# A change to a kernel

A Trainium2 kernel in Tile for eight cores. Each change is traced through the code before it is run; then its result is given, and at the end why.

## The inputs

From the reference program:

~~~python
kernel_name = 'mk_seq_postln_d1_jaxref_r8_28d2cb'
~~~

The reference program's inputs, by name, type and shape, before any split over the cores:

~~~text
L0_attn_x: bfloat16 [4, 1024, 128]
L0_attn_W_Q: bfloat16 [128, 128]
L0_attn_W_K: bfloat16 [128, 128]
L0_attn_W_V: bfloat16 [128, 128]
L0_attn_W_O: bfloat16 [128, 128]
L0_ffn_Wg: bfloat16 [128, 8]
L0_ffn_bg: bfloat16 [8]
L0_ffn_W1: bfloat16 [8, 128, 512]
L0_ffn_b1: bfloat16 [8, 512]
L0_ffn_W2: bfloat16 [8, 512, 128]
L0_ffn_b2: bfloat16 [8, 128]
~~~

## The kernel

This version passes the check below. Lines that stand in the diff are not repeated here, as marked.

~~~python
import numpy as np
from contextlib import ExitStack
from concourse import bass, mybir
from concourse.masks import make_identity
BF = mybir.dt.bfloat16
F32 = mybir.dt.float32
A = mybir.AluOpType
F = mybir.ActivationFunctionType
AX = mybir.AxisListType
B, S, D, H, DK, E, HID = 4, 1024, 128, 16, 8, 8, 512
NQ = 512
SC = 1.0 / float(np.sqrt(8.0))
def input_shard_spec():
    return {"L0_attn_x": (("core_a", "core_b"), None, None)}
def _bf16(a):
    import ml_dtypes
    return np.ascontiguousarray(a.astype(np.float32)).astype(ml_dtypes.bfloat16)
def _tables():
    theta = 1.0 / 10000.0 ** (np.arange(0, DK, 2, dtype=np.float32) / DK)
    ang = np.arange(S, dtype=np.float32)[None, :] * theta.astype(np.float32)[:, None]
    cos, sin = np.cos(ang), np.sin(ang)
    cos8 = np.concatenate([cos, cos], 0)
    sin8 = np.concatenate([-sin, sin], 0)
# ... lines 24 to 79 stand in the diff
        nc.sync.dma_start(w1[:], ins["L0_ffn_W1"][:, :, :].rearrange("e f h -> f e h"))
        w1r0 = cp.tile([128, E, HID], BF, name="w1r0")
        nc.sync.dma_start(w1r0[:], ins["L0_ffn_W1"][:, 0, :].partition_broadcast(128))
        w2 = cp.tile([128, E, 4, D], BF, name="w2")
# ... lines 84 to 142 stand in the diff
            for t in range(4):
                tt = 4 * h + t
# ... lines 145 to 151 stand in the diff
                    j = 2 * jp + jj
                    nc.tensor.matmul(sc[:, jj, co:co + n],
# ... lines 154 to 355 stand in the diff
            nc.scalar.activation(hT[:], ps[:], F.Gelu_apprx_tanh)
# ... lines 357 to 363 stand in the diff
            for m in range(2):
# ... lines 365 to 388 stand in the diff
~~~

## The check

Each version is built for the chip and then run in the instruction-level simulator with its race detector on. The run must end, and the outputs must be finite and agree with the reference within bounds. A version can fail by a data race, a semaphore race, a deadlock, NaN or inf, wrong values, a read of memory that it has not written, or a refusal by the build. The simulator fills memory that was never written with NaN and refuses most reads of bytes that still belong to an earlier tile. Tile gives a tile its slot at its first write; tiles of one tag take their slots in the order in which the code first writes them, while other ready work may be reordered; a deadlock over slots is found when the kernel is built.

## Change 1, to the kernel above

~~~diff
--- before.py
+++ after.py
@@ -24,56 +24,68 @@
     ktab = np.tile(np.concatenate([cos8, cos8, sin8, sin8], 0), (4, 1))
     qfull = np.tile(np.concatenate([cos8, sin8, cos8, sin8], 0), (4, 1))
     per = np.zeros((2, 128, NQ + 64), np.float32)
+    rowid = np.zeros((2, 128, 4), np.float32)
     for p in range(2):
         q = np.arange(NQ)
         rows = 4 * (q // 2) + 2 * p + q % 2
-        per[p, :, :NQ] = qfull[:, rows]
-        per[p, :, NQ:] = rows[None, :64] >= np.arange(128)[:, None]
-    return _bf16(ktab), _bf16(per)
+        per[p, :, :256] = qfull[:, rows[:256]]
+        per[p, :, 256:320] = rows[None, :64] >= np.arange(128)[:, None]
+        per[p, :, 320:] = qfull[:, rows[256:]]
+        rowid[p] = rows.reshape(4, 128).T
+    return _bf16(ktab), _bf16(per), rowid
 class K:
     pass
 def kernel(tc, ins, outs):
     nc = tc.nc
     x = ins["L0_attn_x"]
     out = outs[0]
-    ktab_np, per_np = _tables()
+    ktab_np, per_np, rowid_np = _tables()
     ktab_d = nc.inline_tensor(ktab_np, name="ktab")
     per_d = nc.inline_tensor(per_np, name="pertab")
+    rowid_d = nc.inline_tensor(rowid_np, name="rowidtab")
     st = ExitStack()
     with st:
         cp = st.enter_context(tc.sbuf_pool(name="const", bufs=1))
         wp = st.enter_context(tc.sbuf_pool(name="work", bufs=3))
-        pp = st.enter_context(tc.psum_pool(name="ps", bufs=3))
         pa = st.enter_context(tc.psum_pool(name="pacc", bufs=2))
+        att = ExitStack()
+        pp = att.enter_context(tc.psum_pool(name="ps", bufs=3))
+        cache = {}
         def acc_tile(shape, dt, name):
             return pa.tile(shape, dt, name=name, tag="acc")
+        def ct(shape, dt, name):
+            if name not in cache:
+                cache[name] = cp.tile(shape, dt, name=name)
+            return cache[name]
         wqk = cp.tile([128, 2, D], BF, name="wqk")
         xk = cp.tile([128, 8, D], BF, name="xk")
         xkv = x[0].rearrange("(t s) d -> s t d", s=128)
+        nc.sync.dma_start(xk[:, 0:4, :], xkv[:, 0:4, :])
         nc.scalar.dma_start(wqk[:, 0, :], ins["L0_attn_W_Q"][:, :])
-        nc.sync.dma_start(xk[:, 0:4, :], xkv[:, 0:4, :])
         nc.scalar.dma_start(wqk[:, 1, :], ins["L0_attn_W_K"][:, :])
-        pid_pe = nc.tensor.partition_id()
-        par_pe = pid_pe % 2
         pid = nc.sync.partition_id()
         par = pid % 2
+        par_pe = nc.tensor.partition_id() % 2
+        ktab = cp.tile([128, S], BF, name="ktabs")
         per = cp.tile([128, NQ + 64], BF, name="per")
-        nc.sync.dma_start(per[:], per_d[bass.ds(par, 1), :, :].rearrange("o a b -> (o a) b"))
-        ktab = cp.tile([128, S], BF, name="ktabs")
+        nc.sync.dma_start(per[:, 0:320], per_d[bass.ds(par, 1), :, 0:320].rearrange("o a b -> (o a) b"))
         nc.scalar.dma_start(ktab[:, 0:512], ktab_d[:, 0:512])
         wv = cp.tile([128, D], BF, name="wv")
-        nc.scalar.dma_start(wv[:], ins["L0_attn_W_V"][:, :])
+        nc.sync.dma_start(wv[:], ins["L0_attn_W_V"][:, :])
         nc.sync.dma_start(xk[:, 4:8, :], xkv[:, 4:8, :])
         nc.sync.dma_start(ktab[:, 512:1024], ktab_d[:, 512:1024])
+        nc.sync.dma_start(per[:, 320:576], per_d[bass.ds(par, 1), :, 320:576].rearrange("o a b -> (o a) b"))
         wo = cp.tile([128, D], BF, name="wo")
         nc.sync.dma_start(wo[:], ins["L0_attn_W_O"][:, :])
         xq = cp.tile([128, 2, 2, D], BF, name="xq")
         xv = x[0].rearrange("(h k p m) d -> p k h (m d)", h=2, p=2, m=2)
         nc.sync.dma_start(xq[:].rearrange("k h m d -> k h (m d)"), xv[bass.ds(par, 1)].rearrange("o k h f -> (o k) h f"))
+        rowid = cp.tile([128, 4], F32, name="rowid")
+        nc.sync.dma_start(rowid[:], rowid_d[bass.ds(par, 1)].rearrange("o a b -> (o a) b"))
         wg = cp.tile([128, E], BF, name="wg")
         nc.sync.dma_start(wg[:], ins["L0_ffn_Wg"][:, :])
-        bg = cp.tile([1, E], BF, name="bg")
-        nc.sync.dma_start(bg[:], ins["L0_ffn_bg"][:][None, :])
+        wgr0 = cp.tile([128, E], BF, name="wgr0")
+        nc.sync.dma_start(wgr0[:], ins["L0_ffn_Wg"][0:1, :].rearrange("a b -> (a b)").partition_broadcast(128))
         b2 = cp.tile([E, D], BF, name="b2")
         nc.sync.dma_start(b2[:], ins["L0_ffn_b2"][:, :])
         w1 = cp.tile([128, E, HID], BF, name="w1")
@@ -84,59 +96,75 @@
         nc.sync.dma_start(w2[:], ins["L0_ffn_W2"][:, :, :].rearrange("e (c h) f -> h e c f", h=128))
         ident = cp.tile([128, 128], BF, name="ident")
         make_identity(nc, ident[:])
-        pq = cp.tile([128, H, 2, 2, 8], BF, name="pq")
-        pk = cp.tile([128, H, 2, 2, 8], BF, name="pk")
-        idv = ident[:].rearrange("d (h e) -> d h e", e=8)
-        for r in range(2):
-            nc.vector.tensor_copy(pq[:, :, r, 0, :], idv)
-            nc.vector.tensor_copy(pq[:, :, r, 1, 0:4], idv[:, :, 4:8])
-            nc.vector.tensor_copy(pq[:, :, r, 1, 4:8], idv[:, :, 0:4])
-            nc.vector.tensor_copy(pk[:, :, 0, r, :], idv)
-            nc.vector.tensor_copy(pk[:, :, 1, r, 0:4], idv[:, :, 4:8])
-            nc.vector.tensor_copy(pk[:, :, 1, r, 4:8], idv[:, :, 0:4])
         va = cp.tile([128, 8, H, 9], BF, name="va")
         nc.gpsimd.memset(va[:, :, :, 8], 1.0)
         odd_bufs = []
-        for i in range(8):
-            ob = cp.tile([128, 2, 4, 128], BF, name=f"odd{i}")
+        for g in range(4):
+            ob = cp.tile([128, 4, 2, 128], BF, name=f"odd{g}")
             nc.gpsimd.memset(ob[:, :, :, 0:64], 0.0)
             odd_bufs.append(ob)
-        ones1 = cp.tile([1, 128], BF, name="ones1")
-        nc.gpsimd.memset(ones1[:], 1.0)
+        onec = cp.tile([128, 1], BF, name="onec")
+        nc.gpsimd.memset(onec[:], 1.0)
         mhalf = cp.tile([128, 2], F32, name="mhalf")
         nc.gpsimd.memset(mhalf[:], -0.5)
         iot = cp.tile([128, 2, E], F32, name="iot")
         nc.gpsimd.iota(iot[:], pattern=[[0, 2], [1, E]], base=0, channel_multiplier=0, allow_small_or_imprecise_dtypes=True)
-        mask = per[:, NQ:]
-        wqp = cp.tile([128, 512], BF, name="wqp")
-        wkp = cp.tile([128, 512], BF, name="wkp")
-        wps = pp.tile([128, 2, 512], F32, name="wps", tag="sc")
-        nc.tensor.matmul(wps[:, 0, :], lhsT=wqk[:, 0, :], rhs=pq[:].rearrange("d h a b e -> d (h a b e)"), start=True, stop=True)
-        nc.tensor.matmul(wps[:, 1, :], lhsT=wqk[:, 1, :], rhs=pk[:].rearrange("d h a b e -> d (h a b e)"), start=True, stop=True)
-        nc.scalar.copy(wqp[:], wps[:, 0, :])
-        nc.scalar.copy(wkp[:], wps[:, 1, :])
+        mask = per[:, 256:320]
+        x1h, x1l = [], []
+        for part in range(2):
+            th = cp.tile([128, 2, 128], BF, name=f"x1h{part}")
+            nc.gpsimd.memset(th[:, :, 0:1], 1.0)
+            tl = cp.tile([128, 2, 128], BF, name=f"x1l{part}")
+            nc.gpsimd.memset(tl[:, :, 0:1], 0.0)
+            x1h.append(th)
+            x1l.append(tl)
+        wgd = cp.tile([128, E], F32, name="wgd")
+        wgh = cp.tile([128, E], BF, name="wgh")
+        wgl = cp.tile([128, E], BF, name="wgl")
+        nc.gpsimd.tensor_tensor(wgd[:], wg[:], wgr0[:], op=A.subtract)
+        nc.gpsimd.tensor_copy(wgh[:], wgd[:])
+        nc.gpsimd.tensor_tensor(wgl[:], wgd[:], wgh[:], op=A.subtract)
+        nc.gpsimd.dma_start(wgh[0:1], ins["L0_ffn_bg"][:][None, :])
+        pq = cp.tile([128, H, 2, 2, 8], BF, name="pq")
+        pk = cp.tile([128, H, 2, 2, 8], BF, name="pk")
+        idv = ident[:].rearrange("d (h e) -> d h e", e=8)
+        wqp = cp.tile([128, 2, 512], BF, name="wqp")
         xT = cp.tile([128, S], BF, name="xT")
+        wvT = cp.tile([128, 128], BF, name="wvT")
+        woT = cp.tile([128, 128], BF, name="woT")
+        q2 = cp.tile([128, 4, NQ], BF, name="q2")
+        k2 = cp.tile([128, 4, S], BF, name="k2")
+        xTq = xT[:].rearrange("d (k p m) -> d k p m", p=2, m=2)
+        def pad_weights():
+            for r in range(2):
+                nc.vector.tensor_copy(pq[:, :, r, 0, :], idv)
+                nc.vector.tensor_copy(pq[:, :, r, 1, 0:4], idv[:, :, 4:8])
+                nc.vector.tensor_copy(pq[:, :, r, 1, 4:8], idv[:, :, 0:4])
+            for r in range(2):
+                nc.vector.tensor_copy(pk[:, :, 0, r, :], idv)
+                nc.vector.tensor_copy(pk[:, :, 1, r, 0:4], idv[:, :, 4:8])
+                nc.vector.tensor_copy(pk[:, :, 1, r, 4:8], idv[:, :, 0:4])
+            wps = pp.tile([128, 2, 512], F32, name="wps", tag="sc")
+            nc.tensor.matmul(wps[:, 0, :], lhsT=wqk[:, 0, :], rhs=pq[:].rearrange("d h a b e -> d (h a b e)"), start=True, stop=True)
+            nc.tensor.matmul(wps[:, 1, :], lhsT=wqk[:, 1, :], rhs=pk[:].rearrange("d h a b e -> d (h a b e)"), start=True, stop=True)
+            nc.scalar.copy(wqp[:, :, 0:128], wps[:, :, 0:128])
+            nc.scalar.copy(wqp[:, :, 128:512], wps[:, :, 128:512])
         def xtrans(h):
             ps = acc_tile([128, 4, 128], BF, "xT_ps")
             for t in range(4):
                 nc.tensor.transpose(ps[:, t, :], xk[:, 4 * h + t, :], ident[:])
             nc.vector.tensor_copy(xT[:, h * 512:(h + 1) * 512], ps[:].rearrange("d t s -> d (t s)"))
-        wvT = cp.tile([128, 128], BF, name="wvT")
-        woT = cp.tile([128, 128], BF, name="woT")
         def wtrans(dst, src):
             ps = acc_tile([128, 128], BF, "wt_ps")
             nc.tensor.transpose(ps[:], src[:], ident[:])
             nc.vector.tensor_copy(dst[:], ps[:])
-        q2 = cp.tile([128, 4, NQ], BF, name="q2")
-        k2 = cp.tile([128, 4, S], BF, name="k2")
-        xTq = xT[:].rearrange("d (k p m) -> d k p m", p=2, m=2)
         def project(g, h):
             ps = pp.tile([128, 2, 512], F32, name="pj", tag="sc")
-            nc.tensor.matmul(ps[:, 0, 0:256].rearrange("p (k o m) -> p k o m", o=1, m=2), lhsT=wqp[:, g * 128:(g + 1) * 128],
+            nc.tensor.matmul(ps[:, 0, 0:256].rearrange("p (k o m) -> p k o m", o=1, m=2), lhsT=wqp[:, 0, g * 128:(g + 1) * 128],
                              rhs=xTq[:, 128 * h:128 * h + 128, bass.ds(par_pe, 1), :],
                              start=True, stop=True)
-            nc.tensor.matmul(ps[:, 1, :], lhsT=wkp[:, g * 128:(g + 1) * 128], rhs=xT[:, h * 512:(h + 1) * 512], start=True, stop=True)
-            nc.vector.tensor_tensor(q2[:, g, h * 256:(h + 1) * 256], ps[:, 0, 0:256], per[:, h * 256:(h + 1) * 256], op=A.mult)
+            nc.tensor.matmul(ps[:, 1, :], lhsT=wqp[:, 1, g * 128:(g + 1) * 128], rhs=xT[:, h * 512:(h + 1) * 512], start=True, stop=True)
+            nc.vector.tensor_tensor(q2[:, g, h * 256:(h + 1) * 256], ps[:, 0, 0:256], per[:, h * 320:h * 320 + 256], op=A.mult)
             nc.vector.tensor_tensor(k2[:, g, h * 512:(h + 1) * 512], ps[:, 1, :], ktab[:, h * 512:(h + 1) * 512], op=A.mult)
         def vproj(h):
             ps = acc_tile([128, 4, 128], F32, "pv")
@@ -145,7 +173,25 @@
                 nc.tensor.matmul(ps[:, t, :], lhsT=xT[:, tt * 128:(tt + 1) * 128], rhs=wvT[:], start=True, stop=True)
             nc.vector.tensor_copy(va[:, 4 * h:4 * h + 4, :, 0:8], ps[:].rearrange("s t (h e) -> s t h e", e=8))
         o = cp.tile([128, 4, 128], BF, name="o")
-        def scores(g, jp, pieces):
+        rz = cp.tile([128, 2, 2, H], F32, name="rz")
+        class Acc:
+            def __init__(self, part):
+                self.t = None
+                self.part = part
+            def pv(self, lhsT, t, c, h):
+                first = self.t is None
+                if first:
+                    self.t = acc_tile([128, 2, H, 9], F32, f"acc{self.part}")
+                nc.tensor.matmul(self.t[:, c, h, :], lhsT=lhsT, rhs=va[:, t, h, :],
+                                 start=first, stop=True, skip_group_check=True)
+            def normalize(self):
+                part = self.part
+                nc.vector.reciprocal(rz[:, part], self.t[:, :, :, 8])
+                nc.vector.tensor_tensor(o[:, 2 * part:2 * part + 2, :].rearrange("p c (j e) -> p c j e", e=8),
+                                        self.t[:, :, :, 0:8],
+                                        rz[:, part].unsqueeze(3).broadcast_to([128, 2, H, 8]), op=A.mult)
+        def unit(acc, g, jp, pieces, masked):
+            base = 2 * acc.part
             sc = pp.tile([128, 2, 512], F32, name="sc", tag="sc")
             for (t, co, qo, n) in pieces:
                 for jj in range(2):
@@ -154,202 +200,188 @@
                                      lhsT=k2[32 * j:32 * j + 32, g, t * 128:(t + 1) * 128],
                                      rhs=q2[32 * j:32 * j + 32, g, qo:qo + n],
                                      start=True, stop=True)
-            return sc
-        def expo(sc, pt, masked):
+            pt = wp.tile([128, 2, 512], BF, name="pt", bufs=6)
             nc.scalar.activation(pt[:], sc[:], F.Exp, scale=SC)
             if masked:
                 v = pt[:].rearrange("p j (a b) -> p j a b", b=128)[:, :, 0:4:3, 0:64]
                 mv = mask.rearrange("p (a b c) -> p a b c", a=1, b=1).broadcast_to([128, 2, 2, 64])
                 nc.vector.tensor_tensor(v, v, mv, op=A.mult)
-        class Acc:
-            def __init__(self, part):
-                self.t = acc_tile([128, 2, H, 9], F32, f"acc{part}")
-                self.first = True
-            def pv(self, lhsT, t, c, h):
-                nc.tensor.matmul(self.t[:, c, h, :], lhsT=lhsT, rhs=va[:, t, h, :],
-                                 start=self.first, stop=True, skip_group_check=True)
-                self.first = False
-        def unit(acc, g, jp, pieces, masked, base):
-            sc = scores(g, jp, pieces)
-            pt = wp.tile([128, 2, 512], BF, name="pt", bufs=5)
-            expo(sc, pt, masked)
             def fin():
                 for (t, co, qo, n) in pieces:
                     for c in range(n // 128):
                         for jj in range(2):
                             acc.pv(pt[:, jj, co + c * 128:co + c * 128 + 128], t, qo // 128 + c - base, 4 * g + 2 * jp + jj)
             return fin
-        def odd_unit(acc, g, jp):
-            sc = scores(g, jp, [(2 * i + 1, 64 * i, 64 * (2 * i + 1), 64) for i in range(4)])
-            pt = odd_bufs[2 * g + jp]
+        def odd_unit(acc, g):
+            part = acc.part
+            sc = pp.tile([128, 2, 512], F32, name="sco", tag="sc")
+            for i in range(2):
+                t = 4 * part + 2 * i + 1
+                for j in range(4):
+                    nc.tensor.matmul(sc[:, 0, j * 128 + 64 * i:j * 128 + 64 * i + 64],
+                                     lhsT=k2[32 * j:32 * j + 32, g, t * 128:(t + 1) * 128],
+                                     rhs=q2[32 * j:32 * j + 32, g, 64 * t:64 * t + 64],
+                                     start=True, stop=True)
+            pt = odd_bufs[g]
             v = pt[:, :, :, 64:128]
-            nc.scalar.activation(v, sc[:, :, 0:256].rearrange("p j (a b) -> p j a b", b=64), F.Exp, scale=SC)
-            mv = mask.rearrange("p (a b c) -> p a b c", a=1, b=1).broadcast_to([128, 2, 4, 64])
+            nc.scalar.activation(v, sc[:, 0, :].rearrange("p (j i c) -> p j i c", j=4, i=2), F.Exp, scale=SC)
+            mv = mask.rearrange("p (a b c) -> p a b c", a=1, b=1).broadcast_to([128, 4, 2, 64])
             nc.vector.tensor_tensor(v, v, mv, op=A.mult)
             def fin():
-                odd_pv(acc, g, jp, 0)
+                for i in range(2):
+                    for j in range(4):
+                        acc.pv(pt[:, j, i, :], 4 * part + 2 * i + 1, i, 4 * g + j)
             return fin
-        def odd_pv(acc, g, jp, part):
-            pt = odd_bufs[2 * g + jp]
-            for i in range(2 * part, 2 * part + 2):
-                for jj in range(2):
-                    acc.pv(pt[:, jj, i, :], 2 * i + 1, i - 2 * part, 4 * g + 2 * jp + jj)
-        rz = cp.tile([128, 2, 2, H], F32, name="rz")
-        def normalize(acc, part):
-            nc.vector.reciprocal(rz[:, part], acc.t[:, :, :, 8])
-            nc.vector.tensor_tensor(o[:, 2 * part:2 * part + 2, :].rearrange("p c (j e) -> p c j e", e=8),
-                                    acc.t[:, :, :, 0:8],
-                                    rz[:, part].unsqueeze(3).broadcast_to([128, 2, H, 8]), op=A.mult)
         UA = [(0, 0, 0, 256), (1, 256, 128, 128), (2, 384, 128, 128)]
         UB = [[(0, 0, 256, 256), (1, 256, 256, 256)],
               [(2, 0, 256, 256), (3, 256, 256, 256)],
               [(4, 0, 256, 256), (5, 256, 384, 128), (6, 384, 384, 128)]]
-        xtrans(0)
-        project(0, 0)
         pend = []
-        def push(f, lag=1):
+        def push(f, lag=2):
             pend.append(f)
             while len(pend) > lag:
                 pend.pop(0)()
-        accA = None
-        steps = []
-        for g in range(4):
-            steps += [("ua", g, 0), ("pb", g), ("ua", g, 1), ("pa", g + 1), ("odd", g, 0), ("odd", g, 1)]
-        for s_ in steps:
-            if s_[0] == "ua":
-                if accA is None:
-                    wtrans(wvT, wv)
-                    vproj(0)
-                    accA = Acc(0)
-                push(unit(accA, s_[1], s_[2], UA, True, 0))
-            elif s_[0] == "odd":
-                push(odd_unit(accA, s_[1], s_[2]))
-            elif s_[0] == "pb":
-                if s_[1] == 0:
-                    xtrans(1)
-                project(s_[1], 1)
-                if s_[1] == 0:
-                    vproj(1)
-                    wtrans(woT, wo)
-            elif s_[0] == "pa" and s_[1] < 4:
-                project(s_[1], 0)
-        push(lambda: normalize(accA, 0))
+        accA, accB = Acc(0), Acc(1)
+        ET = mybir.EngineType
+        with tc.manual_schedule(engines={ET.PE, ET.DVE, ET.Activation}):
+            pad_weights()
+            xtrans(0)
+            project(0, 0)
+            push(unit(accA, 0, 0, UA, True))
+            push(unit(accA, 0, 1, UA, True))
+            wtrans(wvT, wv)
+            vproj(0)
+            project(1, 0)
+            push(odd_unit(accA, 0))
+            push(unit(accA, 1, 0, UA, True))
+            push(unit(accA, 1, 1, UA, True))
+            project(2, 0)
+            push(odd_unit(accA, 1))
+            push(unit(accA, 2, 0, UA, True))
+            xtrans(1)
+            push(unit(accA, 2, 1, UA, True))
+            project(3, 0)
+            push(odd_unit(accA, 2))
+            push(unit(accA, 3, 0, UA, True))
+            vproj(1)
+            push(unit(accA, 3, 1, UA, True))
+            project(0, 1)
+            push(odd_unit(accA, 3))
+        def prep_w1():
+            nc.gpsimd.tensor_tensor(w1[:], w1[:], w1r0[:], op=A.subtract)
+            nc.gpsimd.dma_start(w1[0:1], ins["L0_ffn_b1"][:, :][None, :, :])
+        prep_w1()
         T = [K(), K()]
-        def layernorm(src, dst, nm):
-            stt = cp.tile([128, 2, 6], F32, name=f"st{nm}")
-            mv = cp.tile([128, 2, 2], F32, name=f"mv{nm}")
-            rs = cp.tile([128, 2], F32, name=f"rs{nm}")
+        def lnstats(src, nm):
+            stt = ct([128, 2, 6], F32, f"st{nm}")
+            mv = ct([128, 2, 2], F32, f"mv{nm}")
+            rs = ct([128, 2], F32, f"rs{nm}")
             for m in range(2):
                 nc.vector.bn_stats(stt[:, m, :], src[:, m, :])
             for m in range(2):
                 nc.vector.bn_aggr(mv[:, m, :], stt[:, m, :])
             nc.vector.tensor_scalar(rs[:], mv[:, :, 1], 1e-5, None, op0=A.add)
             nc.gpsimd.tensor_tensor(rs[:], rs[:], mhalf[:], op=A.pow)
-            for m in range(2):
-                nc.vector.tensor_scalar(dst[:, m, :], src[:, m, :], mv[:, m, 0:1], rs[:, m:m + 1], op0=A.subtract, op1=A.mult)
+            return mv, rs
         def post(part):
             k = T[part]
             n = str(part)
             oT_ps = acc_tile([128, 2, 128], BF, "oT_ps")
             for c in range(2):
                 nc.tensor.transpose(oT_ps[:, c, :], o[:, 2 * part + c, :], ident[:])
-            oT = cp.tile([128, 256], BF, name="oT" + n)
+            oT = ct([128, 256], BF, "oT" + n)
             nc.vector.tensor_copy(oT[:], oT_ps[:].rearrange("p c q -> p (c q)"))
             oTv = oT[:].rearrange("e (k m) -> e m k", m=2)
             y_ps = acc_tile([128, 2, 128], F32, "y_ps")
             for m in range(2):
                 nc.tensor.matmul(y_ps[:, m, :], lhsT=oTv[:, m, :], rhs=woT[:], start=True, stop=True)
-            xr = cp.tile([128, 2, 128], F32, name="xr" + n)
+            xr = ct([128, 2, 128], F32, "xr" + n)
             nc.vector.tensor_tensor(xr[:], y_ps[:], xq[:, part], op=A.add)
-            k.x1 = cp.tile([128, 2, 128], F32, name="x1" + n)
-            layernorm(xr, k.x1, "a" + n)
-            x1h = cp.tile([128, 2, 128], BF, name="x1h" + n)
-            nc.vector.tensor_copy(x1h[:], k.x1[:])
-            x1l = cp.tile([128, 2, 128], BF, name="x1l" + n)
-            nc.vector.tensor_tensor(x1l[:], k.x1[:], x1h[:], op=A.subtract)
+            mv, rs = lnstats(xr, "a" + n)
+            xh, xl = x1h[part], x1l[part]
+            for m in range(2):
+                nc.vector.tensor_scalar(xh[:, m, 1:128], xr[:, m, 1:128], mv[:, m, 0:1], rs[:, m:m + 1], op0=A.subtract, op1=A.mult)
             xT_ps = acc_tile([128, 2, 2, 128], BF, "xlT_ps")
             for m in range(2):
-                nc.tensor.transpose(xT_ps[:, 0, m, :], x1h[:, m, :], ident[:])
-            for m in range(2):
-                nc.tensor.transpose(xT_ps[:, 1, m, :], x1l[:, m, :], ident[:])
-            k.xf = cp.tile([128, 2, 128], BF, name="xf" + n)
-            xhl = cp.tile([128, 2, 2, 128], BF, name="xhl" + n)
-            nc.vector.tensor_copy(xhl[:], xT_ps[:])
-            nc.gpsimd.tensor_copy(k.xf[:], xhl[:, 0])
-            nc.gpsimd.memset(k.xf[0:1], 1.0)
+                nc.tensor.transpose(xT_ps[:, 0, m, :], xh[:, m, :], ident[:])
+            k.x1 = ct([128, 2, 128], F32, "x1" + n)
+            for m in range(2):
+                nc.vector.tensor_scalar(k.x1[:, m, :], xr[:, m, :], mv[:, m, 0:1], rs[:, m:m + 1], op0=A.subtract, op1=A.mult)
+            nc.vector.tensor_tensor(xl[:, :, 1:128], k.x1[:, :, 1:128], xh[:, :, 1:128], op=A.subtract)
+            for m in range(2):
+                nc.tensor.transpose(xT_ps[:, 1, m, :], xl[:, m, :], ident[:])
+            k.xf = ct([128, 2, 2, 128], BF, "xf" + n)
+            nc.vector.tensor_copy(k.xf[:], xT_ps[:])
             lg_ps = acc_tile([128, 2, E], F32, "lg_ps")
             for m in range(2):
-                nc.tensor.matmul(lg_ps[:, m, :], lhsT=xhl[:, 0, m, :], rhs=wg[:], start=True, stop=False)
-                nc.tensor.matmul(lg_ps[:, m, :], lhsT=xhl[:, 1, m, :], rhs=wg[:], start=False, stop=False)
-                nc.tensor.matmul(lg_ps[:, m, :], lhsT=ones1[:], rhs=bg[:], start=False, stop=True)
-            lg = cp.tile([128, 2, E], F32, name="lg" + n)
+                nc.tensor.matmul(lg_ps[:, m, :], lhsT=k.xf[:, 0, m, :], rhs=wgh[:], start=True, stop=False)
+                nc.tensor.matmul(lg_ps[:, m, :], lhsT=k.xf[:, 0, m, :], rhs=wgl[:], start=False, stop=False)
+                nc.tensor.matmul(lg_ps[:, m, :], lhsT=k.xf[:, 1, m, :], rhs=wgh[:], start=False, stop=True)
+            lg = ct([128, 2, E], F32, "lg" + n)
             nc.vector.tensor_copy(lg[:], lg_ps[:])
-            mx = cp.tile([128, 2, 8], F32, name="mx" + n)
-            ix = cp.tile([128, 2, 8], mybir.dt.uint32, name="ix" + n)
+            mx = ct([128, 2, 8], F32, "mx" + n)
+            ix = ct([128, 2, 8], mybir.dt.uint32, "ix" + n)
             for m in range(2):
                 nc.vector.max(mx[:, m, :], lg[:, m, :])
+            ex = ct([128, 2, E], F32, "exl" + n)
+            th = ct([128, 2, E], F32, "th" + n)
+            nc.vector.tensor_tensor(ex[:], lg[:], mx[:, :, 0:1].broadcast_to([128, 2, E]), op=A.subtract)
+            nc.scalar.activation(th[:], ex[:], F.Tanh, scale=0.5)
+            for m in range(2):
                 nc.vector.max_index(ix[:, m, :], mx[:, m, :], lg[:, m, :])
-            ixf = cp.tile([128, 2, 2], F32, name="ixf" + n)
+            ixf = ct([128, 2, 2], F32, "ixf" + n)
             nc.vector.tensor_copy(ixf[:], ix[:, :, 0:2])
-            ex = cp.tile([128, 2, E], F32, name="exl" + n)
-            nc.vector.tensor_tensor(ex[:], lg[:], mx[:, :, 0:1].broadcast_to([128, 2, E]), op=A.subtract)
-            nc.scalar.activation(ex[:], ex[:], F.Exp)
-            m0 = cp.tile([128, 2, E], F32, name="m0" + n)
-            m1 = cp.tile([128, 2, E], F32, name="m1" + n)
+            m0 = ct([128, 2, E], F32, "m0" + n)
+            m1 = ct([128, 2, E], F32, "m1" + n)
             nc.vector.tensor_tensor(m0[:], iot[:], ixf[:, :, 0:1].broadcast_to([128, 2, E]), op=A.is_equal)
             nc.vector.tensor_tensor(m1[:], iot[:], ixf[:, :, 1:2].broadcast_to([128, 2, E]), op=A.is_equal)
             nc.vector.tensor_tensor(m0[:], m0[:], m1[:], op=A.add)
+            nc.vector.tensor_scalar(ex[:], th[:], -1.0, 1.0, op0=A.mult, op1=A.add)
+            nc.vector.reciprocal(ex[:], ex[:])
+            nc.vector.scalar_tensor_tensor(ex[:], th[:], 1.0, ex[:], op0=A.add, op1=A.mult)
             nc.vector.tensor_tensor(m0[:], m0[:], ex[:], op=A.mult)
-            sm = cp.tile([128, 2, 2], F32, name="sm" + n)
+            sm = ct([128, 2, 2], F32, "sm" + n)
             nc.vector.tensor_reduce(sm[:, 0, :], ex[:], op=A.add, axis=AX.X)
             nc.vector.tensor_reduce(sm[:, 1, :], m0[:], op=A.add, axis=AX.X)
-            den = cp.tile([128, 2], F32, name="den" + n)
+            den = ct([128, 2], F32, "den" + n)
             nc.vector.scalar_tensor_tensor(den[:], sm[:, 0, :], 1e-8, sm[:, 1, :], op0=A.mult, op1=A.add)
             nc.vector.reciprocal(den[:], den[:])
-            k.sel = cp.tile([128, 2, E], F32, name="sel" + n)
+            k.sel = ct([128, 2, E], F32, "sel" + n)
             nc.vector.tensor_tensor(k.sel[:], m0[:], den[:].unsqueeze(2).broadcast_to([128, 2, E]), op=A.mult)
-            selb = cp.tile([128, 2, E], BF, name="selb" + n)
+            selb = ct([128, 2, E], BF, "selb" + n)
             nc.vector.tensor_copy(selb[:], k.sel[:])
             sT_ps = acc_tile([E, 2, 128], BF, "sT_ps")
             for m in range(2):
                 nc.tensor.transpose(sT_ps[:, m, :], selb[:, m, :], ident[:])
-            sT = cp.tile([E, 2, 128], BF, name="sT" + n)
+            sT = ct([E, 2, 128], BF, "sT" + n)
             nc.vector.tensor_copy(sT[:], sT_ps[:])
             bb_ps = acc_tile([128, 2, 128], F32, "bb_ps")
             for m in range(2):
                 nc.tensor.matmul(bb_ps[:, m, :], lhsT=sT[:, m, :], rhs=b2[:], start=True, stop=True)
-            k.ac = cp.tile([128, 2, 128], F32, name="ac" + n)
+            k.ac = ct([128, 2, 128], F32, "ac" + n)
             nc.vector.tensor_tensor(k.ac[:], bb_ps[:], k.x1[:], op=A.add)
-        def prep_w1():
-            nc.gpsimd.tensor_tensor(w1[:], w1[:], w1r0[:], op=A.subtract)
-            nc.gpsimd.dma_start(w1[0:1], ins["L0_ffn_b1"][:, :][None, :, :])
-        accB = [None]
         nu = 0
         for g in range(4):
             for jp in range(2):
                 for ui, u in enumerate(UB):
-                    if accB[0] is None:
-                        push(lambda: None, lag=0)
-                        accB[0] = Acc(1)
-                    f = unit(accB[0], g, jp, u, ui == 2, 2)
-                    if ui == 2:
-                        def f2(f=f, g=g, jp=jp):
-                            f()
-                            odd_pv(accB[0], g, jp, 1)
-                        push(f2)
-                    else:
-                        push(f)
+                    push(unit(accB, g, jp, u, ui == 2))
                     nu += 1
                     if nu == 2:
+                        accA.normalize()
+                        wtrans(woT, wo)
+                    if nu == 4:
                         post(0)
-                    if nu == 3:
-                        prep_w1()
-        push(lambda: normalize(accB[0], 1), lag=0)
+                    if jp == 0 and ui == 2 and g < 3:
+                        project(g + 1, 1)
+            push(odd_unit(accB, g))
+        push(accB.normalize, lag=0)
+        att.close()
+        ph = st.enter_context(tc.psum_pool(name="phid", bufs=2, reuse_waits="tile"))
         every = cp.tile([128, 2, 8, 256], BF, name="every")
         ov = out[:, :, :].rearrange("b (h k p m) d -> h k b (p m d)", h=2, p=2, m=2)
         def w1_mm(part, e):
-            xf2 = T[part].xf[:].rearrange("f m k -> f (m k)")
-            ps = pp.tile([128, 4, 256], F32, name="hps", tag="sc")
+            xf2 = T[part].xf[:, 0].rearrange("f m k -> f (m k)")
+            ps = ph.tile([128, 4, 256], F32, name="hps", tag="hps")
             for c in range(4):
                 nc.tensor.matmul(ps[:, c, :], lhsT=w1[:, e, c * 128:(c + 1) * 128], rhs=xf2, start=True, stop=True)
             hT = wp.tile([128, 4, 256], BF, name="hT", bufs=4)
@@ -357,7 +389,7 @@
             return hT
         def w2_mm(part, e, hT):
             k = T[part]
-            yo = acc_tile([128, 2, 128], F32, "yo")
+            yo = ph.tile([128, 2, 128], F32, name="yo", tag="yo")
             for m in range(2):
                 for c in range(4):
                     nc.tensor.matmul(yo[:, m, :], lhsT=hT[:, c, m * 128:(m + 1) * 128], rhs=w2[:, e, c, :], start=(c == 0), stop=(c == 3))
@@ -365,24 +397,72 @@
                 nc.vector.scalar_tensor_tensor(k.ac[:, m, :], yo[:, m, :], k.sel[:, m, e:e + 1], k.ac[:, m, :], op0=A.mult, op1=A.add)
         def finish(part):
             fin = cp.tile([128, 2, 128], BF, name=f"fin{part}")
-            layernorm(T[part].ac, fin, f"b{part}")
+            src = T[part].ac
+            mv, rs = lnstats(src, f"b{part}")
+            for m in range(2):
+                nc.vector.tensor_scalar(fin[:, m, :], src[:, m, :], mv[:, m, 0:1], rs[:, m:m + 1], op0=A.subtract, op1=A.mult)
             with tc.collective(replica_groups=[list(range(8))], shared_outs=[every[:, part]], sems=1) as cc:
                 (recv,) = cc.sems
                 cc.remote_dma_broadcast_einops(every[:, part], fin[:].rearrange("p m d -> p (m d)"), remote_sem=recv, repeat="R p f -> S p R f")
                 cc.wait_inc(recv, 16, acquire=[every[:, part]])
             nc.sync.dma_start(ov[part], every[:, part].rearrange("k (b p) f -> k b (p f)", p=2))
-        pend2 = []
-        for part in range(2):
+        def slow_attention():
+            kid = ct([128, S], F32, "kid")
+            nc.gpsimd.iota(kid[:], pattern=[[1, S]], base=0, channel_multiplier=0, allow_small_or_imprecise_dtypes=True)
+            mb = ct([128, S], F32, "mb")
+            ssb = ct([128, S], F32, "ssb")
+            pb = ct([128, S], BF, "pb")
+            ptb = ct([128, 8, 128], BF, "ptb")
+            nm = ct([128, 1], F32, "nm")
+            rr = ct([128, 1], F32, "rr")
+            for c in range(4):
+                n = 256 * (c + 1)
+                nc.vector.tensor_scalar(mb[:, :n], kid[:, :n], rowid[:, c:c + 1], -3.0e38, op0=A.is_gt, op1=A.mult)
+                for h in range(H):
+                    g, j = h // 4, h % 4
+                    for k0 in range(0, n, 512):
+                        w = min(512, n - k0)
+                        sps = acc_tile([128, 512], F32, "s_ps")
+                        nc.tensor.matmul(sps[:, :w], lhsT=q2[32 * j:32 * j + 32, g, c * 128:(c + 1) * 128],
+                                         rhs=k2[32 * j:32 * j + 32, g, k0:k0 + w], start=True, stop=True)
+                        nc.vector.tensor_tensor(ssb[:, k0:k0 + w], sps[:, :w], mb[:, k0:k0 + w], op=A.add)
+                    nc.vector.tensor_reduce(nm[:], ssb[:, :n], op=A.max, axis=AX.X)
+                    nc.vector.tensor_scalar(nm[:], nm[:], -SC, None, op0=A.mult)
+                    nc.scalar.activation(pb[:, :n], ssb[:, :n], F.Exp, bias=nm[:], scale=SC)
+                    tps = acc_tile([128, 8, 128], BF, "t_ps")
+                    for t in range(n // 128):
+                        nc.tensor.transpose(tps[:, t, :], pb[:, t * 128:(t + 1) * 128], ident[:])
+                    nc.vector.tensor_copy(ptb[:, :n // 128, :], tps[:, :n // 128, :])
+                    pvs = acc_tile([128, 9], F32, "pv_ps")
+                    for t in range(n // 128):
+                        nc.tensor.matmul(pvs[:], lhsT=ptb[:, t, :], rhs=va[:, t, h, :], start=(t == 0), stop=(t == n // 128 - 1))
+                    nc.vector.reciprocal(rr[:], pvs[:, 8:9])
+                    nc.vector.tensor_scalar(o[:, c, 8 * h:8 * h + 8], pvs[:, 0:8], rr[:], None, op0=A.mult)
+        def ffn(part, mid=None):
+            pend2 = []
             for e in range(E):
-                hT = w1_mm(part, e)
-                pend2.append((part, e, hT))
+                pend2.append((part, e, w1_mm(part, e)))
                 if len(pend2) > 1:
-                    pr, ee, hh = pend2.pop(0)
-                    w2_mm(pr, ee, hh)
-                    if ee == E - 1:
-                        finish(pr)
-                if part == 0 and e == 0:
-                    post(1)
-        pr, ee, hh = pend2.pop(0)
-        w2_mm(pr, ee, hh)
+                    w2_mm(*pend2.pop(0))
+                if e == 0 and mid is not None:
+                    mid()
+            w2_mm(*pend2.pop(0))
+        flag = cp.tile([1, 1], mybir.dt.int32, name="flag")
+        def check_flag():
+            rzf = rz[:].rearrange("p a c h -> p (a c h)")
+            k1 = cp.tile([128, 64], BF, name="ok1")
+            k2_ = cp.tile([128, 64], BF, name="ok2")
+            nc.vector.tensor_scalar(k1[:], rzf, 1e-30, None, op0=A.is_ge)
+            nc.vector.scalar_tensor_tensor(k2_[:], rzf, 1e20, k1[:], op0=A.is_le, op1=A.mult)
+            cps = acc_tile([1, 64], F32, "cnt_ps")
+            nc.tensor.matmul(cps[:], lhsT=onec[:], rhs=k2_[:], start=True, stop=True)
+            cf = cp.tile([1, 1], F32, name="cntf")
+            nc.vector.tensor_reduce(cf[:], cps[:], op=A.add, axis=AX.X)
+            nc.vector.tensor_copy(flag[:], cf[:])
+        def mid():
+            post(1)
+            check_flag()
+        ffn(0, mid)
+        finish(0)
+        ffn(1)
         finish(1)
~~~

### Trace

1. The hunks in order.
 - Tables: `per` becomes 256 q columns, 64 mask columns, 256 q columns; `rowid` [2,128,4] is new.
 - Pools: `pp` moves to an inner stack `att`; `pa` (tag "acc", 2 buffers) stays.
 - Loads: `per` in two DMAs, plus `rowid` and `wgr0`; `bg` goes.
 - Constants: four `odd_bufs` of [128,4,2,128], `onec`, `x1h`/`x1l` with a preset column 0, and `wgd`/`wgh`/`wgl`.
 - Projection: one `wqp` [128,2,512].
 - `Acc` takes its tile lazily; `odd_unit` now covers four heads and one part in a single "sc" tile.
 - Main order: `manual_schedule` on PE, DVE and Activation, lag 2.
 - `post`: tanh form of exp, gate with a row-0 bias.
 - Tail: `att.close()`, pool `ph` (hps, yo), `slow_attention` (defined only), `check_flag`.

2. Is the new `per` layout read as it is written? Columns 0:256 hold `rows[:256]`, 256:320 the mask, 320:576 `rows[256:]`. `project` reads `h * 320:h * 320 + 256`, so 0:256 for h=0 and 320:576 for h=1. `mask = per[:, 256:320]` arrives with the first DMA. The widths sum to 576 = NQ+64. This closes.

3. PSUM space. `pa` has 2 banks; `pp` has 3 × [128,2,512] fp32 = 3 × 4 KiB, 6 banks. The sum is 8. After `att.close()`, `ph` takes hps 2 × 4 KiB = 4 banks and yo 2 banks, again 8 with `pa`.

4. Do the "acc" slots deadlock? First writes in order: xT_ps, wt_ps, pv, accA, xT_ps(1), pv(1), wt_ps(woT), accB. The first fin runs when the third push leaves three pending, after `vproj(0)`, so `va` tiles 0 to 3 exist. accA then holds one slot while xtrans(1) and vproj(1) pass through the other. Twelve pushes leave `[unit(3,1), odd(3)]` pending. UB pushes 1 and 2 pop exactly those, and `accA.normalize()` runs at nu == 2. accB is first written at push 3, after accA's last read in code order. `post(0)` at nu == 4 then uses the other slot one tile at a time: oT_ps, y_ps, xlT_ps, lg_ps, sT_ps, bb_ps. No cycle appears.

5. Does the lazy `start=first` accumulate rightly? Only the first matmul of each accumulator clears the bank's bits; M=128 covers all four quadrants. Later regions find clear bits and overwrite once, then add. accA and accB are separate tiles in separate banks. This closes.

6. Odd unit indices. Part 0: i=0 gives t=1, i=1 gives t=3; part 1 gives t=5 and 7. Query columns start at 64t: 64, 192, 320, 448, the second halves of chunks 0 to 3. `pt[:, j, i, :]` has zeros in 0:64 from the memset and the exponentials in 64:128. The fin uses c=i and head 4g+j. Values are placed correctly, and all 512 columns of `sc[:, 0, :]` are written (j*128 + 64*i, 64 wide).

7. Which array rows and which bank do these odd matmuls use? The lines are `nc.tensor.matmul(sc[:, 0, j * 128 + 64 * i:...], lhsT=k2[32 * j:32 * j + 32, ...], rhs=q2[32 * j:32 * j + 32, ...])` with the inner loop `for j in range(4)`. For g=0, part 0, i=0: j=0 uses partitions 0–31, columns 0:64; j=1 partitions 32–63, columns 128:192; j=2 partitions 64–95, columns 256:320; j=3 partitions 96–127, columns 384:448. All lie in `sc[:, 0, :]`, 512 fp32 = 2 KiB = one bank, and each output spans all four quadrants.

8. Does something order those four? The removed odd unit, like `unit`, wrote `sc[:, jj, ...]` with j = 2jp+jj, so each bank saw one row tile only. In the new one consecutive matmuls are of four different row tiles into one bank. The Trainium skill's tensor-engine page says such matmuls run concurrently, starting about 4 ns apart, and complete in order; that is overlap, not separation. Its PSUM page says different row tiles cannot access one PSUM bank at once, that software must synchronise them, and that a measured overlap raises a collision error at 4 or more columns per matmul; here it is 64.

9. Could Tile or `manual_schedule` insert a wait? Two TensorE instructions on one tile get queue order only, and Tile's bank protection excepts row tiles. `manual_schedule` keeps PE in the written order, which is j=0,1,2,3 back to back. No DVE or ACT instruction stands between; the Exp reads only after all eight. The last trip, g=3, part 1, i=1, repeats the pattern with t=7. The question of step 8 stays open on the printed lines.

10. Gate path. Row 0 of `x1h` transposed is 1.0, of `x1l` 0. `wgh[0:1]` becomes the bias after `wgl` read the zero row difference. LayerNorm's zero sum makes subtracting row 0 harmless. With th = tanh(x/2), (1+th)/(1-th) equals exp(x), and x ≤ 0 keeps the divisor at least 1. Values hold.

11. Tail. `check_flag` runs in `mid`, after both normalizes wrote all of `rz`; `onec` is memset, `cps` is [1,64] fp32. `flag` has no reader and `slow_attention` no caller. `xf[:, 0]` keeps the shape w1 needs. The collective lines are unchanged in form.

12. Weighing. Slots, layout and values trace clean. The one unclosed place is the bank shared by four row tiles in `odd_unit`, met at the first odd unit with nothing between the writes. The forecast is a PSUM bank conflict between TensorE writes, reported as a race.

Verdict before the run: it fails with a data race (chance of passing: 17 in 100).

### Result

The version failed with a data race.

~~~text
concourse.bass_interp.WorkerRaceCondition: Worker process crashed during simulation: 1 (exit code 1), 2 (exit code 1), 3 (exit code 1), 4 (exit code 1), 5 (exit code 1), 6 (exit code 1), 7 (exit code 1), 8 (exit code 1)
Worker 1 raised bass_rust.PsumBankConflict: PSUM bank conflict (core 0): PE WRITE(sco_252) and the earlier PE WRITE(sco_252) both use PSUM bank 4, partitions 0-31, and nothing orders them: the earlier instruction is PE instruction #56 and engine PE is only synchronized with PE instructions through #42. PSUM collision: two Tensor Engine matmuls from different row tiles (stationary operands at SBUF partitions 0 and 32, tiling mode 32x128) write the same PSUM bank quadrant (partitions 0-127 and 0-127) without ordering. The PE array runs different row tiles of one tiling mode concurrently; on trn2 [cut]
Prior Instruction I-253 :  PE Matmult out=[dt.float32@sco_252_set:[[1024, 128], [1, 64]]] in=[dt.bfloat16@q2_184_set+64:[[2048, 32], [1, 64]], dt.bfloat16@k2_185_set+128:[[4096, 32], [1, 128]]] start_tensor_calc=True stop_tensor_calc=True tile_size=(32, 128) tile_position=(0, 0) ldweights=False  layer=timed_kernel
Current Instruction I-254 :  PE Matmult out=[dt.float32@sco_252_set+128:[[1024, 128], [1, 64]]] in=[dt.bfloat16@q2_184_set+65600:[[2048, 32], [1, 64]], dt.bfloat16@k2_185_set+131200:[[4096, 32], [1, 128]]] start_tensor_calc=True stop_tensor_calc=True tile_size=(32, 128) tile_position=(32, 0) ldweights=False  layer=timed_kernel
Prior Instruction Traceback:
File "kernel.py", line 255, in kernel
push(odd_unit(accA, 0))
File "kernel.py", line 221, in odd_unit
nc.tensor.matmul(sc[:, 0, j * 128 + 64 * i:j * 128 + 64 * i + 64],
~~~

## Trying a fix

Steps 7 to 9 found it: I-253 and I-254, stationary operands at partitions 0 and 32, write `sco_252` at offsets 0 and 128, both in PSUM bank 4. PE #56 is unordered. Giving each bank one row tile needs no wait or explicit drain between them, and the four heads of one `g` then take two tiles.

~~~diff
--- before.py
+++ after.py
@@ -215,15 +215,17 @@
         def odd_unit(acc, g):
             part = acc.part
-            sc = pp.tile([128, 2, 512], F32, name="sco", tag="sc")
-            for i in range(2):
-                t = 4 * part + 2 * i + 1
-                for j in range(4):
-                    nc.tensor.matmul(sc[:, 0, j * 128 + 64 * i:j * 128 + 64 * i + 64],
-                                     lhsT=k2[32 * j:32 * j + 32, g, t * 128:(t + 1) * 128],
-                                     rhs=q2[32 * j:32 * j + 32, g, 64 * t:64 * t + 64],
-                                     start=True, stop=True)
             pt = odd_bufs[g]
+            for jp in range(2):
+                sc = pp.tile([128, 2, 512], F32, name="sco", tag="sc")
+                for i in range(2):
+                    t = 4 * part + 2 * i + 1
+                    for jj in range(2):
+                        j = 2 * jp + jj
+                        nc.tensor.matmul(sc[:, jj, 64 * i:64 * i + 64],
+                                         lhsT=k2[32 * j:32 * j + 32, g, t * 128:(t + 1) * 128],
+                                         rhs=q2[32 * j:32 * j + 32, g, 64 * t:64 * t + 64],
+                                         start=True, stop=True)
+                nc.scalar.activation(pt[:, 2 * jp:2 * jp + 2, :, 64:128], sc[:, :, 0:128].rearrange("p j (i c) -> p j i c", i=2), F.Exp, scale=SC)
             v = pt[:, :, :, 64:128]
-            nc.scalar.activation(v, sc[:, 0, :].rearrange("p (j i c) -> p j i c", j=4, i=2), F.Exp, scale=SC)
             mv = mask.rearrange("p (a b c) -> p a b c", a=1, b=1).broadcast_to([128, 4, 2, 64])
             nc.vector.tensor_tensor(v, v, mv, op=A.mult)
~~~

Each bank now holds only row tile 2*jp+jj, as in `unit`, and its next user waits for the Exp that reads it. The two tiles rotate through the three existing "sc" slots, so PSUM stays at 8 banks, and every wait points backward in the written order. Layout of `pt`, the mask and `fin` stay as they were. The remaining risk is a later fault in the gate path or the tail that this early stop hid. Chance of passing: 77 in 100.

The patched version passed the check.

The run confirms that the two-tile `odd_unit` passes with the gate path, the tail and the slot order in place; the patched version was not run on a chip. The patch cures the fault, since each bank gets one row tile. It gives up packing four heads and one part into a single "sc" tile under one Exp: each of the eight calls now takes two of each. No hunk was tested alone.

## Why change 1 failed

The deciding rule stands in the Trainium skill's PSUM page: different row tiles may not access one PSUM bank at the same time, and software must order them. Queue order on TensorE does not do this. Before the change, `j = 2 * jp + jj` with `sc[:, jj, ...]` kept one row tile to a bank, and the Exp had to read a tile before its slot was written again.

A chip would be harmed: the page measured error 1004 for this pairing at four or more columns, and here there are 64.

The trace in hindsight. The forecast was right. Steps 7 and 8 decided it and hold, and step 12 placed the fault at the first odd unit, where the run stopped. Step 5 overreaches where it puts accA and accB in separate banks: by step 4 accB is first written after accA's last read, so it may take the bank that accA gave back. Its conclusion stands, because accB's own first matmul clears that bank's bits. Recounted: 576 columns of `per`, 8 banks before and after `att.close()`, twelve pushes before the UB loop, t=7 on the last trip. Step 9 leaned on a guess, that `manual_schedule` only keeps the written order; that builder's code is not printed. The result settles the doubt it left open, since the message finds no ordering. The pass of the patched version, which leaves every other hunk as it was, agrees with the conclusions of steps 4, 10 and 11 on slots, gate and tail, but does not prove each of them alone.

To carry over. When a change packs matmuls whose stationary operands start at different 32-partition offsets into one PSUM tile, list the row tile and the bank of each output: two row tiles of one tiling mode in one bank quadrant need an ordering beyond the PE queue.
